# A change to a kernel

A Trainium2 kernel in Tile for eight cores. Each change is traced through the code before it is run; then its result is given, and at the end why.

## The inputs

From the reference program:

~~~python
kernel_name = 'mk_rec_standalone_d1_rec_r8_928428'
~~~

The reference program's inputs, by name, type and shape, before any split over the cores:

~~~text
r_strength: bfloat16 [512, 4, 4]
r_x: bfloat16 [512, 256]
L0_rec_er_W1: bfloat16 [256, 256]
L0_rec_er_b1: bfloat16 [256]
L0_rec_er_g1: bfloat16 [256]
L0_rec_er_be1: bfloat16 [256]
L0_rec_er_W2: bfloat16 [2048, 256]
L0_rec_er_b2: bfloat16 [2048]
L0_rec_ei_W1: bfloat16 [256, 256]
L0_rec_ei_b1: bfloat16 [256]
L0_rec_ei_g1: bfloat16 [256]
L0_rec_ei_be1: bfloat16 [256]
L0_rec_ei_W2: bfloat16 [2048, 256]
L0_rec_ei_b2: bfloat16 [2048]
L0_rec_Wq_r: bfloat16 [512, 512]
L0_rec_bq_r: bfloat16 [512]
L0_rec_Wq_i: bfloat16 [512, 512]
L0_rec_bq_i: bfloat16 [512]
L0_rec_Wk_r: bfloat16 [512, 512]
L0_rec_bk_r: bfloat16 [512]
L0_rec_Wk_i: bfloat16 [512, 512]
L0_rec_bk_i: bfloat16 [512]
L0_rec_Wv_r: bfloat16 [512, 512]
L0_rec_bv_r: bfloat16 [512]
L0_rec_Wv_i: bfloat16 [512, 512]
L0_rec_bv_i: bfloat16 [512]
L0_rec_Wo_r: bfloat16 [512, 512]
L0_rec_bo_r: bfloat16 [512]
L0_rec_Wo_i: bfloat16 [512, 512]
L0_rec_bo_i: bfloat16 [512]
L0_rec_int_Wr: bfloat16 [4, 512, 512]
L0_rec_int_Wi: bfloat16 [4, 512, 512]
L0_rec_meas_Mr: bfloat16 [512, 512]
L0_rec_meas_Mi: bfloat16 [512, 512]
L0_rec_post_W: bfloat16 [512, 512]
L0_rec_post_b: bfloat16 [512]
L0_rec_post_g: bfloat16 [512]
L0_rec_post_be: bfloat16 [512]
~~~

## The kernel

This version passes the check below.

~~~python
import numpy as np
import ml_dtypes
from concourse import mybir
AF = mybir.ActivationFunctionType
OP = mybir.AluOpType
AX = mybir.AxisListType
ET = mybir.EngineType
BF = mybir.dt.bfloat16
F32 = mybir.dt.float32
ALL = ("core_a", "core_b", "hbm")
P = "L0_rec_"
TINY = 2.0 ** -60
LNEXP = "natural_log_exp_and_others"
def input_shard_spec():
    return {"r_x": (ALL, None), "r_strength": (ALL, None, None)}
def _ap(t):
    return t[tuple(slice(None) for _ in t.shape)]
def _consts():
    c = np.zeros((128, 432), np.float32)
    p = np.arange(128)
    c[p, p] = 1.0
    for m in range(64):
        c[m + 64, 128 + m] = 1.0
        c[m, 128 + 64 + m] = -1.0
    c[p, 256 + p % 32] = 1.0
    c[p, 288 + p % 8] = 1.0
    c[p, 296 + p % 64] = 1.0
    c[p, 360 + p % 64] = -1.0
    c[:, 424:432] = np.where(p[:, None] % 8 == np.arange(8)[None], 0.0, -1e30)
    return c.astype(ml_dtypes.bfloat16)
def kernel(tc, ins, outs):
    with tc.manual_schedule(engines={ET.PE, ET.Activation, ET.DVE, ET.SP, ET.Pool}):
        _body(tc, ins, outs)
SEGS = ((0, 2, 256), (1, 4, 128), (3, 4, 128))
QS = ((0, 0, slice(0, 256, 2)), (0, 128, slice(256, 512, 2)), (1, 0, slice(1, 512, 4)), (2, 0, slice(3, 512, 4)))
def _body(tc, ins, outs):
    nc = tc.nc
    I = lambda n: _ap(ins[P + n])
    cdram = nc.inline_tensor(_consts(), "kconsts")
    with tc.sbuf_pool(name="w", bufs=1) as wp, tc.sbuf_pool(name="k", bufs=2) as kp, \
            tc.psum_pool(name="ps", bufs=8) as pp:
        def bank(dt=F32, n=512):
            return pp.tile([128, n], dt, name="bank", tag="bank")
        mm = nc.tensor.matmul
        V, A_, G = nc.vector, nc.scalar, nc.gpsimd
        rowt = wp.tile([1, 2, 256], BF, name="rowt")
        one1 = wp.tile([1, 64], BF, name="one1")
        V.memset(one1[:], 1.0)
        browA = wp.tile([128, 128], BF, name="browA")
        V.memset(browA[:], 0.0)
        zero = wp.tile([128, 512], BF, name="zero")
        V.memset(zero[:], 0.0)
        browB = wp.tile([128, 128], BF, name="browB")
        V.memset(browB[:], 0.0)
        cst = wp.tile([128, 432], BF, name="cst")
        ident = cst[:, 0:128]
        perm = cst[:, 128:256]
        msk = cst[:, 288:296]
        d64 = cst[:, 296:360]
        xn = wp.tile([64, 256], BF, name="xn")
        w1n = wp.tile([128, 2, 2, 256], BF, name="w1n")
        a128 = lambda n: I(n).rearrange("(a b) -> a b", b=128)
        a64 = lambda n: I(n).rearrange("(a b) -> a b", b=64)
        w2T = wp.tile([128, 2, 2, 2048], BF, name="w2T")
        w2n = wp.tile([128, 2, 16, 256], BF, name="w2n")
        G.dma_start(out=cst[:], in_=cdram[:, :])
        nc.sync.dma_start(out=xn[:], in_=_ap(ins["r_x"]))
        A_.dma_start(out=w1n[:, 0], in_=I("er_W1").rearrange("(c p) k -> p c k", p=128))
        nc.sync.dma_start(out=w1n[:, 1], in_=I("ei_W1").rearrange("(c p) k -> p c k", p=128))
        for r, t in enumerate(("er", "ei")):
            G.dma_start(out=rowt[:, r], in_=I(t + "_b1").unsqueeze(0))
        for r, t in enumerate(("er", "ei")):
            for g in range(4):
                nc.sync.dma_start(out=w2n[:, r, 4 * g:4 * g + 4],
                                  in_=I(t + "_W2")[512 * g:512 * g + 512].rearrange("(c p) k -> p c k", p=128))
        for r, t in enumerate(("er", "ei")):
            (A_ if r == 0 else G).dma_start(out=browA[2 * r:2 * r + 2, :], in_=a128(t + "_g1"))
            (A_ if r == 0 else G).dma_start(out=browA[4 + 2 * r:6 + 2 * r, :], in_=a128(t + "_be1"))
        for r, t in enumerate(("er", "ei")):
            (A_ if r == 0 else G).dma_start(out=browA[32 + 16 * r:48 + 16 * r, :], in_=a128(t + "_b2"))
        for o, nm in ((0, "bq"), (8, "bk")):
            for r, t in enumerate(("_r", "_i")):
                G.dma_start(out=browB[o:o + 8, 64 * r:64 * r + 64], in_=a64(nm + t))
        for r, t in enumerate(("_r", "_i")):
            G.dma_start(out=browB[16 + 4 * r:20 + 4 * r, :], in_=a128("bv" + t))
        A_.preload_act_table(AF.Gelu)
        st = wp.tile([128, 2, 4], BF, name="st")
        pbt = wp.tile([128, 3, 256], BF, name="pbt")
        BD = wp.tile([128, 8, 2, 128], BF, name="BD")
        def late_loads():
            for r, t in enumerate(("_r", "_i")):
                for o, nm in ((32, "bq"), (36, "bk")):
                    G.dma_start(out=browB[o + 2 * r:o + 2 * r + 2, :], in_=a128(nm + t)[0:2])
            for r, t in enumerate(("_r", "_i")):
                G.dma_start(out=browB[24 + 4 * r:28 + 4 * r, :], in_=a128("bo" + t))
            G.memset(BD[:], 0.0)
        def later_loads():
            for i in range(2):
                G.dma_start(out=st[64 * i:64 * i + 64],
                            in_=_ap(ins["r_strength"]).rearrange("b (s i) j -> i b s j", i=2)[i])
            for k, t in enumerate(("post_b", "post_g", "post_be")):
                for o in range(2):
                    G.dma_start(out=pbt[64 * o:64 * o + 64, k],
                                in_=I(t)[256 * o:256 * o + 256].unsqueeze(0).broadcast_to([64, 256]))
        wq = {}
        for nm in ("Wq", "Wk", "Wv", "Wo"):
            wq[nm] = wp.tile([128, 2, 4, 512], BF, name=nm)
            for r, t in enumerate(("_r", "_i")):
                nc.sync.dma_start_transpose(out=wq[nm][:, r], in_=I(nm + t))
        iw = []
        for s, (e0, es, w) in enumerate(SEGS):
            iw.append([wp.tile([128, 4, 4, w], BF, name=f"iw{s}{k}") for k in range(2)])
            for k, t in enumerate(("int_Wr", "int_Wi")):
                nc.sync.dma_start_transpose(out=iw[s][k][:].rearrange("p c n e -> p c (n e)"),
                                            in_=I(t).rearrange("n e k -> (n e) k")[e0::es])
        mw = wp.tile([128, 2, 4, 512], BF, name="mw")
        for r, t in enumerate(("meas_Mr", "meas_Mi")):
            nc.sync.dma_start_transpose(out=mw[:, r], in_=I(t))
        pw = wp.tile([128, 4, 512], BF, name="pw")
        nc.sync.dma_start_transpose(out=pw[:], in_=I("post_W"))
        onec = wp.tile([128, 1], BF, name="onec")
        V.memset(onec[:], 1.0)
        e8 = wp.tile([128, 1], F32, name="e8")
        V.memset(e8[:], 1e-8)
        l8 = wp.tile([128, 1], F32, name="l8")
        V.memset(l8[:], float(np.log(0.125)))
        nh = wp.tile([128, 1], F32, name="nh")
        V.memset(nh[:], -0.5)
        tny = wp.tile([128, 1], F32, name="tny")
        V.memset(tny[:], TINY)
        def warm(n, w=512):
            wb = bank()
            for _ in range(n):
                mm(wb[:, 0:w], lhsT=zero[:, 0:128], rhs=zero[:, 0:w], start=True, stop=True)
        def rsqrt_pool(out, in_, eps, sgn=None):
            t = kp.tile([128, 1], F32, name="rsq")
            if sgn is None:
                V.tensor_scalar(t[:], in_, eps, None, OP.add)
            else:
                V.tensor_scalar(t[:], in_, sgn, eps, OP.mult, OP.add)
            G.tensor_tensor(out, t[:], nh[:], OP.pow)
        warm(6)
        tb = bank(BF, 1024)
        for c in range(2):
            nc.tensor.transpose(tb[:, 64 * c:64 * c + 64], xn[:, 128 * c:128 * c + 128], ident[0:64, 0:64])
        xT = wp.tile([128, 2, 64], BF, name="xT")
        V.tensor_copy(xT[:].rearrange("p a b -> p (a b)"), tb[:, 0:128])
        w1T = wp.tile([128, 2, 2, 256], BF, name="w1T")
        for r in range(2):
            tw = bank(BF, 1024)
            for k in range(2):
                for c in range(2):
                    nc.tensor.transpose(tw[:, 256 * k + 128 * c:256 * k + 128 * c + 128],
                                        w1n[:, r, c, 128 * k:128 * k + 128], ident)
            V.tensor_copy(w1T[:, r].rearrange("p a b -> p (a b)"), tw[:, 0:512])
        def w2t(r, g, eng):
            tw = bank(BF, 1024)
            for k in range(2):
                for c in range(4):
                    nc.tensor.transpose(tw[:, 512 * k + 128 * c:512 * k + 128 * c + 128],
                                        w2n[:, r, 4 * g + c, 128 * k:128 * k + 128], ident)
            if eng is None:
                A_.copy(w2T[:, r, 0, 512 * g:512 * g + 512], tw[:, 0:512])
                V.tensor_copy(w2T[:, r, 1, 512 * g:512 * g + 512], tw[:, 512:1024])
            else:
                eng(w2T[:, r, :, 512 * g:512 * g + 512], tw[:].rearrange("p (k m) -> p k m", k=2))
        hp = bank()
        for r in range(2):
            mm(hp[64 * r:64 * r + 64, 0:256], lhsT=one1[:], rhs=rowt[:, r], start=True, stop=False)
        for r in range(2):
            for k in range(2):
                mm(hp[64 * r:64 * r + 64, 0:256], lhsT=xT[:, k, :], rhs=w1T[:, r, k, :], start=False, stop=(k == 1))
        bs = kp.tile([128, 6], F32, name="bs")
        mv = kp.tile([128, 2], F32, name="mv")
        V.bn_stats(bs[:], hp[:, 0:256])
        V.bn_aggr(mv[:], bs[:])
        rst = kp.tile([128, 1], F32, name="rst")
        rsqrt_pool(rst[:], mv[:, 1:2], 1e-5)
        late_loads()
        w2t(0, 0, A_.copy)
        w2t(0, 1, V.tensor_copy)
        bps = bank(BF, 1024)
        nc.tensor.transpose(bps[:, 0:128], browA[:], ident)
        bcA = wp.tile([128, 64], F32, name="bcA")
        xh = wp.tile([128, 256], BF, name="xh")
        V.tensor_scalar(xh[:], hp[:, 0:256], mv[:, 0:1], rst[:], OP.subtract, OP.mult)
        V.tensor_copy(bcA[:], bps[:, 0:64])
        w2t(0, 2, A_.copy)
        w2t(0, 3, V.tensor_copy)
        tp = bank(BF, 1024)
        for c in range(2):
            nc.tensor.transpose(tp[:, 128 * c:128 * c + 128], xh[:, 128 * c:128 * c + 128], ident)
        hT = wp.tile([128, 2, 2, 64], BF, name="hT")
        for r in range(2):
            for c in range(2):
                A_.activation(hT[:, r, c, :], tp[:, 128 * c + 64 * r:128 * c + 64 * r + 64], AF.Gelu,
                              bias=bcA[:, 4 + 2 * r + c:5 + 2 * r + c], scale=bcA[:, 2 * r + c:2 * r + c + 1])
        sT = wp.tile([128, 2, 4, 256], BF, name="sT")
        def sproj(r):
            sps = [bank(), bank()]
            vec = (r,)
            for hb in range(2):
                for cc in range(2):
                    if hb not in vec:
                        a = 32 + 16 * r + 2 * hb + cc
                        sel = ident[:, a:a + 13:4].unsqueeze(1).unsqueeze(3).broadcast_to([128, 8, 4, 8])
                        mm(sps[hb][:, 256 * cc:256 * cc + 256], lhsT=browA[:], rhs=sel, start=(cc == 0), stop=False,
                           skip_group_check=True)
            for n, hb in ((0, 0), (0, 1), (1, 0), (1, 1), (2, 0), (2, 1), (3, 0), (3, 1)):
                for cc in range(2):
                    o = sps[hb][:, 256 * cc:256 * cc + 256].rearrange("p (g n b) -> p n g b", g=8, n=4)[:, n]
                    m0 = n * 512 + (2 * hb + cc) * 128
                    for k in range(2):
                        mm(o, lhsT=w2T[:, r, k, m0:m0 + 128], rhs=hT[:, r, k, :],
                           start=(hb in vec and k == 0 and n == 0 and cc == 0), stop=(k == 1), skip_group_check=True)
                if r == 0 and (n, hb) == (1, 1):
                    w2t(1, 2, V.tensor_copy)
                if n == 3:
                    dst = sT[:, r, 2 * hb:2 * hb + 2, :]
                    if hb in vec:
                        for cc in range(2):
                            a = 32 + 16 * r + 2 * hb + cc
                            V.tensor_tensor(dst[:, cc].rearrange("p (g n b) -> p g n b", g=8, n=4),
                                            sps[hb][:, 256 * cc:256 * cc + 256].rearrange(
                                                "p (g n b) -> p g n b", g=8, n=4),
                                            bcA[:, a:a + 13:4].unsqueeze(1).unsqueeze(3).broadcast_to([128, 8, 4, 8]),
                                            OP.add)
                    else:
                        A_.copy(dst.rearrange("p a b -> p (a b)"), sps[hb][:])
        w2t(1, 0, V.tensor_copy)
        w2t(1, 1, A_.copy)
        sproj(0)
        w2t(1, 3, V.tensor_copy)
        sproj(1)
        bpb = bank(BF, 1024)
        nc.tensor.transpose(bpb[:, 0:128], browB[:], ident)
        bcB = wp.tile([128, 40], F32, name="bcB")
        V.tensor_copy(bcB[:], bpb[:, 0:40])
        S = wp.tile([128, 2, 2, 128], BF, name="S")
        avg = wp.tile([128, 2, 64], F32, name="avg")
        def build_s():
            G.tensor_tensor(S[:].rearrange("p a c (j b) -> p (a c j) b", b=64),
                            st[:].rearrange("p a j -> p (a j)").unsqueeze(2).broadcast_to([128, 8, 64]),
                            d64.unsqueeze(1).broadcast_to([128, 8, 64]), OP.mult)
            G.tensor_scalar(avg[:], d64.unsqueeze(1).broadcast_to([128, 2, 64]), 1.0 / 512, None, OP.mult)
        qT = wp.tile([128, 8, 256], BF, name="qT")
        qP = wp.tile([128, 8, 256], BF, name="qP")
        kT = wp.tile([128, 8, 256], BF, name="kT")
        vv = wp.tile([128, 2, 2, 512], BF, name="vv")
        def proj(nm, dst, bo, hp_, eng):
            ps = bank()
            for q in range(2):
                h = 2 * hp_ + q
                for k in range(4):
                    for r in range(2):
                        mm(ps[64 * r:64 * r + 64, 256 * q:256 * q + 256], lhsT=wq[nm][:, r, k, 64 * h:64 * h + 64],
                           rhs=sT[:, r, k, :], start=(k == 0), stop=(k == 3))
            if eng == 0:
                for q in range(2):
                    h = 2 * hp_ + q
                    A_.activation(dst[:, h, :], ps[:, 256 * q:256 * q + 256], AF.Identity, bias=bcB[:, bo + h:bo + h + 1])
            else:
                V.tensor_tensor(dst[:, 2 * hp_:2 * hp_ + 2, :], ps[:].rearrange("p (a b) -> p a b", a=2),
                                bcB[:, bo + 2 * hp_:bo + 2 * hp_ + 2].unsqueeze(2).broadcast_to([128, 2, 256]), OP.add)
            return ps
        def qturn(hs):
            V.tensor_copy(qP[0:64, hs, :], qT[64:128, hs, :])
            V.tensor_scalar(qP[64:128, hs, :], qT[0:64, hs, :], -1.0, None, OP.mult)
        def pair(nm, dst, r, b0, engs):
            ps = bank()
            for p in range(2):
                for k in range(4):
                    mm(ps[:, 256 * p:256 * p + 256], lhsT=wq[nm][:, r, k, 128 * p:128 * p + 128], rhs=sT[:, r, k, :],
                       start=(p == 0 and k == 0), stop=(k == 3), skip_group_check=True)
            b0 += 2 * r
            for o in range(2):
                sl = slice(64 * o, 64 * o + 64)
                if engs[o] == 0:
                    for p in range(2):
                        A_.activation(dst[64 * r:64 * r + 64, 2 * p + o, :], ps[sl, 256 * p:256 * p + 256], AF.Identity,
                                      bias=bcB[sl, b0 + p:b0 + p + 1])
                else:
                    V.tensor_tensor(dst[64 * r:64 * r + 64, o:4:2, :], ps[sl].rearrange("p (a b) -> p a b", a=2),
                                    bcB[sl, b0:b0 + 2].unsqueeze(2).broadcast_to([64, 2, 256]), OP.add)
        def scores(hc):
            sc = bank()
            mm(sc[:], lhsT=ident,
               rhs=cst[:, 424:432].unsqueeze(1).broadcast_to([128, 64, 8]), start=True, stop=False,
               skip_group_check=True)
            for a in range(2):
                lq = (qT, qP)[a]
                for hh in range(4):
                    h = 4 * hc + hh
                    for t in range(2):
                        c0 = 256 * a + 32 * (2 * hh + t)
                        for j in range(4):
                            g = 128 * t + 32 * j
                            mm(sc[32 * j:32 * j + 32, c0:c0 + 32],
                               lhsT=lq[:, h, g:g + 32], rhs=kT[:, h, g:g + 32], start=False, stop=True,
                               skip_group_check=True)
            return sc
        def softmax_ops(hc, sc):
            red = kp.tile([128, 64], F32, name="red")
            m2 = kp.tile([128, 32], F32, name="m2")
            mg = kp.tile([128, 8, 4], F32, name="mg")
            mx = kp.tile([128, 8], F32, name="mx")
            sm = kp.tile([128, 8], F32, name="sm")
            wt = kp.tile([128, 8, 4], BF, name="wt")
            we = kp.tile([128, 8, 32], BF, name="we")
            wT = kp.tile([128, 8, 32], BF, name="wT")
            def bd(j, eng):
                o = BD[32 * j:32 * j + 32, 4 * hc:4 * hc + 4, :, 32 * j:32 * j + 32].rearrange("p h t f -> p (h t) f")
                eng(o, wT[32 * j:32 * j + 32])
            return dict(
                red=lambda: V.tensor_reduce(red[:], sc[:].rearrange("p (g b) -> p g b", b=8), AX.X, OP.max),
                sq=lambda: V.tensor_tensor(red[:], red[:], red[:], OP.mult),
                m2=lambda: V.tensor_tensor(m2[:], red[:, 0:32], red[:, 32:64], OP.add),
                ln=lambda: A_.activation(m2[:], m2[:], AF.Ln, bias=e8[:]),
                mag=lambda: A_.activation(mg[:].rearrange("p a b -> p (a b)"), m2[:], AF.Exp, bias=l8[:], scale=0.5),
                mx=lambda: V.tensor_reduce(mx[:], mg[:], AX.X, OP.max),
                sub=lambda: V.tensor_tensor(mg[:], mg[:], mx[:].unsqueeze(2).broadcast_to([128, 8, 4]), OP.subtract),
                exp=lambda: A_.activation(mg[:], mg[:], AF.Exp),
                sum=lambda: V.tensor_reduce(sm[:], mg[:], AX.X, OP.add),
                rec=lambda: V.reciprocal(sm[:], sm[:]),
                wt=lambda: V.tensor_tensor(wt[:], mg[:], sm[:].unsqueeze(2).broadcast_to([128, 8, 4]), OP.mult),
                we=lambda: V.tensor_tensor(we[:].rearrange("p a (b c) -> p (a b) c", c=8),
                                           wt[:].rearrange("p a b -> p (a b)").unsqueeze(2).broadcast_to([128, 32, 8]),
                                           msk.unsqueeze(1).broadcast_to([128, 32, 8]), OP.mult),
                tr=lambda: V.transpose(wT[:].rearrange("p a b -> p (a b)"), we[:].rearrange("p a b -> p (a b)")),
                bd0=lambda: [bd(j, V.tensor_copy) for j in range(2)],
                bd1=lambda: [bd(j, V.tensor_copy) for j in range(2, 4)],
                bdx=lambda: [bd(j, e) for j, e in enumerate((V.tensor_copy, G.tensor_copy, V.tensor_copy, G.tensor_copy))],
                bdm=lambda: [bd(j, e) for j, e in enumerate((V.tensor_copy, V.tensor_copy, A_.copy, G.tensor_copy))],
            )
        def steps(ops, names):
            for n in names.split():
                ops[n]()
        def vproj(t, r, eng):
            ps = bank()
            for k in range(4):
                mm(ps[:], lhsT=sT[:, r, k, 128 * t:128 * t + 128], rhs=wq["Wv"][:, r, k, :], start=(k == 0), stop=(k == 3))
            (A_.copy if eng == 0 else V.tensor_copy)(vv[:, t, r, :], ps[:])
        oT = [wp.tile([128, 4, 256], BF, name=f"oT{r}") for r in range(2)]
        def attn_out(hc, r, obs):
            for cc in range(2):
                ob = obs[r, cc] = bank()
                for t in range(2):
                    for par in range(2):
                        h = 4 * hc + 2 * cc + par
                        mm(ob[64 * par:64 * par + 64, 128 * t:128 * t + 128],
                           lhsT=vv[:, t, r, 64 * h:64 * h + 64], rhs=BD[:, h, t, :], start=True, stop=True)
        def out_evac(hc, r, cc, ob, eng):
            b = bcB[:, 16 + 4 * r + 2 * hc + cc:17 + 4 * r + 2 * hc + cc]
            if eng == 0:
                A_.activation(oT[r][:, 2 * hc + cc, :], ob[:, 0:256], AF.Identity, bias=b)
            else:
                V.tensor_scalar(oT[r][:, 2 * hc + cc, :], ob[:, 0:256], b, None, OP.add)
        aT = [wp.tile([128, 4, 4, 2, 32], BF, name=f"aT{r}") for r in range(3)]
        wops = {}
        def wo(hc, r, ep):
            if hc == 0:
                wops[r, ep] = bank()
            ps = wops[r, ep]
            for e2 in range(2):
                ec = 2 * ep + e2
                o = ps[:, 256 * e2:256 * e2 + 256].rearrange("p (n g f) -> p g n f", n=4, g=8)
                for c in (2 * hc, 2 * hc + 1):
                    mm(o, lhsT=wq["Wo"][:, r, c, 128 * ec:128 * ec + 128], rhs=oT[r][:, c, :],
                       start=(c == 0 and e2 == 0), stop=(c == 3), skip_group_check=True)
            if hc == 1:
                b0 = 24 + 4 * r + 2 * ep
                dst = aT[r][:, 2 * ep:2 * ep + 2].rearrange("p e n t f -> p e (n t f)")
                if r == 1:
                    for e2 in range(2):
                        A_.activation(dst[:, e2], ps[:, 256 * e2:256 * e2 + 256], AF.Identity,
                                      bias=bcB[:, b0 + e2:b0 + e2 + 1])
                else:
                    V.tensor_tensor(dst, ps[:].rearrange("p (e f) -> p e f", e=2),
                                    bcB[:, b0:b0 + 2].unsqueeze(2).broadcast_to([128, 2, 256]), OP.add)
        def neg(ep):
            V.tensor_scalar(aT[2][:, 2 * ep:2 * ep + 2].rearrange("p e n t f -> p (e n t f)"),
                            aT[1][:, 2 * ep:2 * ep + 2].rearrange("p e n t f -> p (e n t f)"), -1.0, None, OP.mult)
        RI = [None] * 4
        def integ(q_, w):
            s, c0, _ = QS[q_]
            if RI[q_] is None:
                RI[q_] = bank()
            kq = [(k, q) for k in range(4) for q in range(2)]
            if q_ == 0:
                kq = [(k + 2 * g, q) for g in range(2) for q in (1, 0) for k in range(2)]
            for i, (k, q) in enumerate(kq):
                a = aT[((0, 2), (1, 0))[q][w]]
                for n in range(4):
                    h, f = 64 * (n % 2), 256 * q + 128 * (n // 2)
                    mm(RI[q_][h:h + 64, f:f + 128], lhsT=a[:, k, n].rearrange("p t f -> p (t f)"),
                       rhs=iw[s][w][:, k, n, c0:c0 + 128], start=(w == 0 and i == 0 and n < 2),
                       stop=(w == 1 and k == 3), skip_group_check=True)
        class Quarter:
            def __init__(self, i):
                self.i = i
                self.sq = wp.tile([128, 2, 256], BF, name=f"sqr{i}")
                self.rib = wp.tile([128, 2, 256], BF, name=f"rib{i}")
                self.m2 = wp.tile([128, 256], BF, name=f"mq{i}")
                self.lg = wp.tile([128, 256], F32, name=f"lg{i}")
                self.rv = wp.tile([128, 256], BF, name=f"rv{i}")
                self.z = wp.tile([128, 256], BF, name=f"z{i}")
                self.u = wp.tile([128, 2, 256], BF, name=f"u{i}")
                self.c = wp.tile([128, 2, 256], BF, name=f"c{i}")
            def sq3(self):
                A_.activation(self.sq[:].rearrange("p q f -> p (q f)"), RI[self.i][:], AF.Square)
                V.tensor_tensor(self.m2[:], self.sq[:, 0], self.sq[:, 1], OP.add)
                A_.copy(self.rib[:].rearrange("p q f -> p (q f)"), RI[self.i][:])
            def sqr(self, rib_act):
                A_.activation(self.sq[:].rearrange("p q f -> p (q f)"), RI[self.i][:], AF.Square)
                V.tensor_tensor(self.m2[:], self.sq[:, 0], self.sq[:, 1], OP.add)
                (A_.copy if rib_act else V.tensor_copy)(self.rib[:].rearrange("p q f -> p (q f)"), RI[self.i][:])
            def lnexp(self):
                G.tensor_scalar(self.z[:], self.m2[:], 0.0, None, OP.is_equal)
                A_.activation(self.lg[:], self.m2[:], AF.Ln, bias=tny[:])
                A_.activation(self.rv[:], self.lg[:], AF.Exp, scale=-0.5)
            def unit(self):
                V.tensor_tensor(self.u[:], self.rib[:], self.rv[:].unsqueeze(1).broadcast_to([128, 2, 256]), OP.mult)
            def mix_u(self):
                self.A = bank()
                av = self.A[:].rearrange("p (q d e) -> p q d e", q=2, d=2)
                for d in range(2):
                    for i in range(2):
                        mm(av[:, :, d], lhsT=S[:, i, d], rhs=self.u[:, :, 128 * i:128 * i + 128],
                           start=(d == 0 and i == 0), stop=(i == 1), skip_group_check=True)
            def mix_z(self, zsep=False):
                self.C = bank()
                for d in range(2):
                    for i in range(2):
                        mm(self.C[:, 128 * d:128 * d + 128], lhsT=S[:, i, d], rhs=self.z[:, 128 * i:128 * i + 128],
                           start=(d == 0 and i == 0), stop=(zsep and i == 1), skip_group_check=True)
            def vsum(self):
                V.tensor_tensor(self.rv[:], self.c[:, 0], self.c[:, 1], OP.add)
                V.tensor_tensor(self.rv[:], self.C[:, 0:256], self.rv[:], OP.add)
            def dots(self):
                V.tensor_tensor(self.c[:].rearrange("p q f -> p (q f)"), self.A[:],
                                self.u[:].rearrange("p q f -> p (q f)"), OP.mult)
            def mix_split(self):
                self.Ad = [bank(), bank()]
                self.Cd = [bank(), bank()]
                for d in range(2):
                    for i in range(2):
                        mm(self.Ad[d][:, 0:256].rearrange("p (q e) -> p q e", q=2), lhsT=S[:, i, d],
                           rhs=self.u[:, :, 128 * i:128 * i + 128], start=(i == 0), stop=(i == 1))
                for d in range(2):
                    for i in range(2):
                        mm(self.Cd[d][:, 0:128], lhsT=S[:, i, d], rhs=self.z[:, 128 * i:128 * i + 128],
                           start=(i == 0), stop=False, skip_group_check=True)
            def dots_split(self, d):
                f = slice(128 * d, 128 * d + 128)
                V.tensor_tensor(self.c[:, :, f], self.Ad[d][:, 0:256].rearrange("p (q e) -> p q e", q=2),
                                self.u[:, :, f], OP.mult)
            def dsum_split(self, d):
                f = slice(128 * d, 128 * d + 128)
                for q in range(2):
                    mm(self.Cd[d][:, 0:128], lhsT=ident, rhs=self.c[:, q, f], start=False, stop=(q == 1),
                       skip_group_check=True)
            def weigh_split(self, d):
                V.tensor_tensor(tq[:, d, :, QS[self.i][2]], self.rib[:, :, 128 * d:128 * d + 128],
                                self.Cd[d][:, 0:128].unsqueeze(1).broadcast_to([128, 2, 128]), OP.mult)
            def dsum(self):
                for q in range(2):
                    mm(self.C[:, 0:256], lhsT=ident, rhs=self.c[:, q], start=False, stop=(q == 1), skip_group_check=True)
            def ccopy(self):
                A_.copy(self.rv[:], self.C[:, 0:256])
            def weigh(self, eng, copied=False, qs=(0, 1)):
                out = tq[:, :, :, QS[self.i][2]].rearrange("p t q e -> p q t e")
                cv = (self.rv[:] if copied else self.C[:, 0:256]).rearrange("p (t e) -> p t e", t=2)
                for q in qs:
                    eng.tensor_tensor(out[:, q], self.rib[:, q].rearrange("p (t e) -> p t e", t=2), cv, OP.mult)
        tq = wp.tile([128, 2, 2, 512], BF, name="tq")
        def tail():
            sps = [bank(), bank()]
            s3 = wp.tile([128, 4, 3, 64], BF, name="s3")
            for cp in range(2):
                v = sps[cp][:, 0:256].rearrange("p (c k b) -> p c k b", c=2, k=2)
                for cc in range(2):
                    for q in range(2):
                        for i in range(2):
                            e = 128 * (2 * cp + cc)
                            mm(v[:, cc, q, :], lhsT=tq[:, i, q, e:e + 128], rhs=d64, start=(i == 0), stop=(i == 1))
                (V.tensor_copy if cp == 0 else A_.copy)(s3[:, 2 * cp:2 * cp + 2, 1:3], v)
            for cp in range(2):
                V.tensor_scalar(s3[:, 2 * cp:2 * cp + 2, 0], s3[:, 2 * cp:2 * cp + 2, 2], -1.0, None, OP.mult)
            warm(1)
            ssq = wp.tile([128, 4, 2, 64], BF, name="ssq")
            V.tensor_tensor(ssq[:], s3[:, :, 1:3], s3[:, :, 1:3], OP.mult)
            amp = wp.tile([128, 4, 64], BF, name="amp")
            po = bank()
            npb = bank()
            mps = [bank(), bank()]
            for op_ in range(2):
                mp = mps[op_]
                for w, k in ((0, 1), (1, 0)):
                    for d in range(4):
                        for o2 in range(2):
                            oc = 2 * op_ + o2
                            mm(mp[:, 128 * o2:128 * o2 + 128], lhsT=mw[:, w, d, 128 * oc:128 * oc + 128],
                               rhs=s3[:, d, k:k + 2].rearrange("p q b -> p (q b)"),
                               start=(w == 0 and d == 0 and o2 == 0), stop=(w == 1 and d == 3), skip_group_check=True)
            for d in range(4):
                for q in range(2):
                    for o in range(2):
                        mm(npb[64 * o:64 * o + 64, 0:1], lhsT=ssq[:, d, q, :], rhs=onec[:],
                           start=(d == 0 and q == 0), stop=(d == 3 and q == 1))
            msq = [kp.tile([128, 2, 2, 64], F32, name="msq") for _ in range(2)]
            ma = [kp.tile([128, 2, 64], F32, name="ma") for _ in range(2)]
            def msquare(op_):
                A_.activation(msq[op_][:].rearrange("p o q b -> p (o q b)"), mps[op_][:, 0:256], AF.Square)
                V.tensor_tensor(ma[op_][:], msq[op_][:, :, 0, :], msq[op_][:, :, 1, :], OP.add)
            def mroot(op_):
                A_.activation(amp[:, 2 * op_:2 * op_ + 2], ma[op_][:], AF.Exp, scale=0.5)
            msquare(0)
            A_.activation(ma[0][:], ma[0][:], AF.Ln, bias=tny[:])
            msquare(1)
            mroot(0)
            A_.activation(ma[1][:], ma[1][:], AF.Ln, bias=tny[:])
            mroot(1)
            A_.preload_act_table(AF.Gelu)
            rn = kp.tile([128, 1], F32, name="rn")
            rsqrt_pool(rn[:], npb[:, 0:1], 1e-8)
            am_ = bank()
            av_ = avg[:].rearrange("p a b -> p (a b)")
            for k in range(4):
                for o in range(2):
                    mm(po[64 * o:64 * o + 64, 0:256], lhsT=amp[:, k, :], rhs=pw[:, k, 256 * o:256 * o + 256],
                       start=(k == 0), stop=(k == 3))
            warm(2)
            y = kp.tile([128, 256], F32, name="y")
            sums = kp.tile([128, 2], F32, name="sums")
            V.scalar_tensor_tensor(y[:], po[:, 0:256], rn[:], pbt[:, 0, :], OP.mult, OP.add, accum_out=sums[:, 0:1])
            y2 = kp.tile([128, 256], F32, name="y2")
            V.scalar_tensor_tensor(y2[:], y[:], 1.0 / 512, y[:], OP.mult, OP.mult, accum_out=sums[:, 1:2])
            mm(am_[:, 0:1], lhsT=av_, rhs=sums[:, 0:1], start=True, stop=True)
            m2 = kp.tile([128, 1], F32, name="m2")
            A_.activation(m2[:], am_[:, 0:1], AF.Square)
            me = kp.tile([128, 1], F32, name="me")
            A_.mul(me[:], am_[:, 0:1], -1.0)
            oth = kp.tile([128, 1], F32, name="oth")
            for o in range(2):
                V.tensor_scalar(oth[64 * o:64 * o + 64], sums[64 - 64 * o:128 - 64 * o, 1:2], 1e-5, None, OP.add)
            nv = kp.tile([128, 1], F32, name="nv")
            V.scalar_tensor_tensor(nv[:], oth[:], sums[:, 1:2], m2[:], OP.add, OP.subtract)
            rs2 = kp.tile([128, 1], F32, name="rs2")
            G.tensor_tensor(rs2[:], nv[:], nh[:], OP.pow)
            V.scalar_tensor_tensor(y[:], y[:], me[:], pbt[:, 1, :], OP.add, OP.mult)
            V.scalar_tensor_tensor(y[:], y[:], rs2[:], pbt[:, 2, :], OP.mult, OP.add)
            return y
        pair("Wq", qT, 0, 32, (0, 0))
        later_loads()
        build_s()
        pair("Wq", qT, 1, 32, (0, 1))
        qturn(slice(0, 4))
        proj("Wq", qT, 0, 2, 0)
        proj("Wq", qT, 0, 3, 1)
        qturn(slice(4, 8))
        pair("Wk", kT, 0, 36, (0, 1))
        pair("Wk", kT, 1, 36, (0, 1))
        A_.preload_act_table_set(LNEXP)
        proj("Wk", kT, 8, 2, 1)
        sc0 = scores(0)
        s0 = softmax_ops(0, sc0)
        steps(s0, "red sq m2 ln mag")
        proj("Wk", kT, 8, 3, 1)
        steps(s0, "mx sub exp")
        vproj(0, 1, 0)
        sc1 = scores(1)
        s1 = softmax_ops(1, sc1)
        steps(s0, "sum rec")
        steps(s1, "red")
        steps(s0, "wt")
        steps(s1, "sq m2")
        steps(s0, "we tr bdx")
        vproj(1, 1, 0)
        steps(s1, "ln mag")
        vproj(0, 0, 0)
        steps(s1, "mx sub exp")
        vproj(1, 0, 0)
        steps(s1, "sum rec wt")
        ob0 = {}
        attn_out(0, 1, ob0)
        out_evac(0, 1, 0, ob0[1, 0], 0)
        out_evac(0, 1, 1, ob0[1, 1], 1)
        warm(1)
        attn_out(0, 0, ob0)
        steps(s1, "we tr bdm")
        wo(0, 1, 0)
        out_evac(0, 0, 0, ob0[0, 0], 0)
        wo(0, 1, 1)
        out_evac(0, 0, 1, ob0[0, 1], 1)
        ob1 = {}
        for r in (1, 0):
            attn_out(1, r, ob1)
            for cc in range(2):
                out_evac(1, r, cc, ob1[r, cc], cc)
        wo(0, 0, 0)
        wo(0, 0, 1)
        wo(1, 1, 0)
        wo(1, 0, 0)
        wo(1, 1, 1)
        wo(1, 0, 1)
        neg(0)
        neg(1)
        Q = [Quarter(i) for i in range(4)]
        integ(0, 0)
        integ(0, 1)
        Q[0].sqr(False)
        Q[0].lnexp()
        Q[0].unit()
        integ(1, 0)
        integ(1, 1)
        Q[1].sqr(False)
        Q[1].lnexp()
        integ(2, 0)
        Q[1].unit()
        integ(2, 1)
        Q[0].mix_u()
        Q[0].mix_z(True)
        Q[0].dots()
        Q[2].sqr(True)
        Q[2].lnexp()
        Q[0].vsum()
        Q[0].weigh(G, True)
        integ(3, 0)
        integ(3, 1)
        Q[2].unit()
        Q[1].mix_u()
        Q[2].mix_u()
        Q[1].mix_z()
        Q[2].mix_z()
        Q[3].sq3()
        Q[1].dots()
        Q[3].lnexp()
        Q[2].dots()
        warm(1, 128)
        Q[1].dsum()
        Q[1].ccopy()
        Q[1].weigh(G, True)
        Q[2].dsum()
        Q[2].ccopy()
        Q[3].unit()
        Q[3].mix_split()
        Q[2].weigh(G, True, qs=(1,))
        Q[3].dots_split(0)
        Q[3].dots_split(1)
        Q[2].weigh(V, qs=(0,))
        warm(1, 128)
        Q[3].dsum_split(0)
        Q[3].dsum_split(1)
        warm(2)
        Q[3].weigh_split(0)
        Q[3].weigh_split(1)
        yo = wp.tile([128, 256], BF, name="yo")
        every = wp.tile([128, 8, 256], BF, name="every")
        ov = _ap(outs[0]).rearrange("(r b) (o f) -> o b r f", r=8, o=2)
        parts = [slice(32 * i, 32 * i + 32) for i in range(4)]
        with tc.collective(replica_groups=[list(range(8))], shared_outs=[every[p] for p in parts], sems=len(parts)) as cc:
            y = tail()
            A_.activation(yo[:], y[:], AF.Gelu)
            for i, p in enumerate(parts):
                cc.remote_dma_broadcast_einops(every[p], yo[p], remote_sem=cc.sems[i], repeat="R p f -> S p R f")
            for i, p in enumerate(parts):
                cc.wait_inc(cc.sems[i], 16, acquire=[every[p]])
        for i, p in enumerate(parts):
            (nc.sync if i % 2 == 0 else A_).dma_start(out=ov[p.start // 64, p.start % 64:p.start % 64 + p.stop - p.start],
                                                      in_=every[p])
~~~

## The check

Each version is built for the chip and then run in the instruction-level simulator with its race detector on. The run must end, and the outputs must be finite and agree with the reference within bounds. A version can fail by a data race, a semaphore race, a deadlock, NaN or inf, wrong values, a read of memory that it has not written, or a refusal by the build. The simulator fills memory that was never written with NaN and refuses most reads of bytes that still belong to an earlier tile. Tile gives a tile its slot at its first write; tiles of one tag take their slots in the order in which the code first writes them, while other ready work may be reordered; a deadlock over slots is found when the kernel is built.

## Change 1, to the kernel above

~~~diff
--- before.py
+++ after.py
@@ -37,7 +37,7 @@
     nc = tc.nc
     I = lambda n: _ap(ins[P + n])
     cdram = nc.inline_tensor(_consts(), "kconsts")
-    with tc.sbuf_pool(name="w", bufs=1) as wp, tc.sbuf_pool(name="k", bufs=2) as kp, \
+    with tc.sbuf_pool(name="w", bufs=1) as wp, tc.sbuf_pool(name="k", bufs=1) as kp, \
             tc.psum_pool(name="ps", bufs=8) as pp:
         def bank(dt=F32, n=512):
             return pp.tile([128, n], dt, name="bank", tag="bank")
@@ -414,8 +414,9 @@
                 A_.activation(self.sq[:].rearrange("p q f -> p (q f)"), RI[self.i][:], AF.Square)
                 V.tensor_tensor(self.m2[:], self.sq[:, 0], self.sq[:, 1], OP.add)
                 (A_.copy if rib_act else V.tensor_copy)(self.rib[:].rearrange("p q f -> p (q f)"), RI[self.i][:])
+            def isz(self):
+                G.tensor_scalar(self.z[:], self.m2[:], 0.0, None, OP.is_equal)
             def lnexp(self):
-                G.tensor_scalar(self.z[:], self.m2[:], 0.0, None, OP.is_equal)
                 A_.activation(self.lg[:], self.m2[:], AF.Ln, bias=tny[:])
                 A_.activation(self.rv[:], self.lg[:], AF.Exp, scale=-0.5)
             def unit(self):
@@ -476,14 +477,16 @@
         def tail():
             sps = [bank(), bank()]
             s3 = wp.tile([128, 4, 3, 64], BF, name="s3")
+            sv = [p[:, 0:256].rearrange("p (c k b) -> p c k b", c=2, k=2) for p in sps]
+            for i in range(2):
+                for cp in range(2):
+                    for cc in range(2):
+                        for q in range(2):
+                            e = 128 * (2 * cp + cc)
+                            mm(sv[cp][:, cc, q, :], lhsT=tq[:, i, q, e:e + 128], rhs=d64,
+                               start=(i == 0 and cc == 0 and q == 0), stop=(i == 1), skip_group_check=True)
             for cp in range(2):
-                v = sps[cp][:, 0:256].rearrange("p (c k b) -> p c k b", c=2, k=2)
-                for cc in range(2):
-                    for q in range(2):
-                        for i in range(2):
-                            e = 128 * (2 * cp + cc)
-                            mm(v[:, cc, q, :], lhsT=tq[:, i, q, e:e + 128], rhs=d64, start=(i == 0), stop=(i == 1))
-                (V.tensor_copy if cp == 0 else A_.copy)(s3[:, 2 * cp:2 * cp + 2, 1:3], v)
+                (V.tensor_copy if cp == 0 else A_.copy)(s3[:, 2 * cp:2 * cp + 2, 1:3], sv[cp])
             for cp in range(2):
                 V.tensor_scalar(s3[:, 2 * cp:2 * cp + 2, 0], s3[:, 2 * cp:2 * cp + 2, 2], -1.0, None, OP.mult)
             warm(1)
@@ -492,34 +495,38 @@
             amp = wp.tile([128, 4, 64], BF, name="amp")
             po = bank()
             npb = bank()
-            mps = [bank(), bank()]
-            for op_ in range(2):
-                mp = mps[op_]
+            ocs = ((0, 1), (2,), (3,))
+            mps = [bank() for _ in ocs]
+            for g, oc_ in enumerate(ocs):
                 for w, k in ((0, 1), (1, 0)):
                     for d in range(4):
-                        for o2 in range(2):
-                            oc = 2 * op_ + o2
-                            mm(mp[:, 128 * o2:128 * o2 + 128], lhsT=mw[:, w, d, 128 * oc:128 * oc + 128],
+                        for x, oc in enumerate(oc_):
+                            mm(mps[g][:, 128 * x:128 * x + 128], lhsT=mw[:, w, d, 128 * oc:128 * oc + 128],
                                rhs=s3[:, d, k:k + 2].rearrange("p q b -> p (q b)"),
-                               start=(w == 0 and d == 0 and o2 == 0), stop=(w == 1 and d == 3), skip_group_check=True)
+                               start=(w == 0 and d == 0 and x == 0), stop=(w == 1 and d == 3), skip_group_check=True)
             for d in range(4):
                 for q in range(2):
                     for o in range(2):
                         mm(npb[64 * o:64 * o + 64, 0:1], lhsT=ssq[:, d, q, :], rhs=onec[:],
                            start=(d == 0 and q == 0), stop=(d == 3 and q == 1))
-            msq = [kp.tile([128, 2, 2, 64], F32, name="msq") for _ in range(2)]
-            ma = [kp.tile([128, 2, 64], F32, name="ma") for _ in range(2)]
-            def msquare(op_):
-                A_.activation(msq[op_][:].rearrange("p o q b -> p (o q b)"), mps[op_][:, 0:256], AF.Square)
-                V.tensor_tensor(ma[op_][:], msq[op_][:, :, 0, :], msq[op_][:, :, 1, :], OP.add)
-            def mroot(op_):
-                A_.activation(amp[:, 2 * op_:2 * op_ + 2], ma[op_][:], AF.Exp, scale=0.5)
+            msq = [kp.tile([128, len(o), 2, 64], F32, name=f"msq{g}") for g, o in enumerate(ocs)]
+            ma = [kp.tile([128, len(o), 64], F32, name=f"ma{g}") for g, o in enumerate(ocs)]
+            def msquare(g):
+                A_.activation(msq[g][:].rearrange("p o q b -> p (o q b)"), mps[g][:, 0:128 * len(ocs[g])], AF.Square)
+                V.tensor_tensor(ma[g][:], msq[g][:, :, 0, :], msq[g][:, :, 1, :], OP.add)
+            def mlog(g):
+                A_.activation(ma[g][:], ma[g][:], AF.Ln, bias=tny[:])
+            def mroot(g):
+                A_.activation(amp[:, ocs[g][0]:ocs[g][-1] + 1], ma[g][:], AF.Exp, scale=0.5)
             msquare(0)
-            A_.activation(ma[0][:], ma[0][:], AF.Ln, bias=tny[:])
             msquare(1)
+            mlog(0)
+            msquare(2)
+            mlog(1)
             mroot(0)
-            A_.activation(ma[1][:], ma[1][:], AF.Ln, bias=tny[:])
+            mlog(2)
             mroot(1)
+            mroot(2)
             A_.preload_act_table(AF.Gelu)
             rn = kp.tile([128, 1], F32, name="rn")
             rsqrt_pool(rn[:], npb[:, 0:1], 1e-8)
@@ -547,9 +554,11 @@
             V.scalar_tensor_tensor(nv[:], oth[:], sums[:, 1:2], m2[:], OP.add, OP.subtract)
             rs2 = kp.tile([128, 1], F32, name="rs2")
             G.tensor_tensor(rs2[:], nv[:], nh[:], OP.pow)
-            V.scalar_tensor_tensor(y[:], y[:], me[:], pbt[:, 1, :], OP.add, OP.mult)
-            V.scalar_tensor_tensor(y[:], y[:], rs2[:], pbt[:, 2, :], OP.mult, OP.add)
-            return y
+            yg = kp.tile([128, 256], BF, name="yg")
+            V.scalar_tensor_tensor(yg[:], y[:], me[:], pbt[:, 1, :], OP.add, OP.mult)
+            yf = kp.tile([128, 256], BF, name="yf")
+            V.scalar_tensor_tensor(yf[:], yg[:], rs2[:], pbt[:, 2, :], OP.mult, OP.add)
+            return yf
         pair("Wq", qT, 0, 32, (0, 0))
         later_loads()
         build_s()
@@ -562,32 +571,37 @@
         pair("Wk", kT, 1, 36, (0, 1))
         A_.preload_act_table_set(LNEXP)
         proj("Wk", kT, 8, 2, 1)
-        sc0 = scores(0)
-        s0 = softmax_ops(0, sc0)
+        proj("Wk", kT, 8, 3, 1)
+        s0 = softmax_ops(0, scores(0))
+        s1 = softmax_ops(1, scores(1))
         steps(s0, "red sq m2 ln mag")
-        proj("Wk", kT, 8, 3, 1)
-        steps(s0, "mx sub exp")
         vproj(0, 1, 0)
-        sc1 = scores(1)
-        s1 = softmax_ops(1, sc1)
-        steps(s0, "sum rec")
-        steps(s1, "red")
-        steps(s0, "wt")
-        steps(s1, "sq m2")
-        steps(s0, "we tr bdx")
+        steps(s1, "red sq")
+        steps(s0, "mx")
+        steps(s1, "m2")
+        steps(s0, "sub")
+        steps(s1, "ln")
+        steps(s0, "exp")
+        steps(s1, "mag")
         vproj(1, 1, 0)
-        steps(s1, "ln mag")
+        steps(s0, "sum")
+        steps(s1, "mx")
+        steps(s0, "rec")
+        steps(s1, "sub exp")
+        steps(s0, "wt we")
         vproj(0, 0, 0)
-        steps(s1, "mx sub exp")
+        steps(s1, "sum")
+        steps(s0, "tr")
+        steps(s1, "rec")
+        steps(s0, "bdx")
         vproj(1, 0, 0)
-        steps(s1, "sum rec wt")
+        steps(s1, "wt we")
         ob0 = {}
         attn_out(0, 1, ob0)
         out_evac(0, 1, 0, ob0[1, 0], 0)
         out_evac(0, 1, 1, ob0[1, 1], 1)
-        warm(1)
         attn_out(0, 0, ob0)
-        steps(s1, "we tr bdm")
+        steps(s1, "tr bdm")
         wo(0, 1, 0)
         out_evac(0, 0, 0, ob0[0, 0], 0)
         wo(0, 1, 1)
@@ -609,11 +623,13 @@
         integ(0, 0)
         integ(0, 1)
         Q[0].sqr(False)
+        Q[0].isz()
         Q[0].lnexp()
         Q[0].unit()
         integ(1, 0)
         integ(1, 1)
         Q[1].sqr(False)
+        Q[1].isz()
         Q[1].lnexp()
         integ(2, 0)
         Q[1].unit()
@@ -622,36 +638,37 @@
         Q[0].mix_z(True)
         Q[0].dots()
         Q[2].sqr(True)
+        Q[2].isz()
         Q[2].lnexp()
         Q[0].vsum()
         Q[0].weigh(G, True)
         integ(3, 0)
+        Q[1].mix_u()
+        Q[1].mix_z(True)
+        Q[2].unit()
+        Q[1].dots()
+        Q[1].vsum()
+        Q[1].weigh(G, True)
         integ(3, 1)
-        Q[2].unit()
-        Q[1].mix_u()
         Q[2].mix_u()
-        Q[1].mix_z()
         Q[2].mix_z()
+        warm(1)
         Q[3].sq3()
-        Q[1].dots()
+        Q[2].dots()
         Q[3].lnexp()
-        Q[2].dots()
-        warm(1, 128)
-        Q[1].dsum()
-        Q[1].ccopy()
-        Q[1].weigh(G, True)
+        Q[3].isz()
         Q[2].dsum()
         Q[2].ccopy()
+        Q[2].weigh(G, True)
+        warm(1)
         Q[3].unit()
         Q[3].mix_split()
-        Q[2].weigh(G, True, qs=(1,))
         Q[3].dots_split(0)
         Q[3].dots_split(1)
-        Q[2].weigh(V, qs=(0,))
         warm(1, 128)
         Q[3].dsum_split(0)
         Q[3].dsum_split(1)
-        warm(2)
+        warm(1)
         Q[3].weigh_split(0)
         Q[3].weigh_split(1)
         yo = wp.tile([128, 256], BF, name="yo")
~~~

### Trace

1. The hunks, in order.
- `kp` goes from `bufs=2` to `bufs=1`. Every tag in that pool (`rsq`, `bs`, `mv`, `red`, `m2`, `mg`, `mx`, `sm`, `wt`, `we`, `wT`, `rn`, `y` and so on) has one slot.
- `lnexp` loses its `is_equal` line, which becomes `isz` on Pool, writing `self.z`.
- `tail` runs `i` outermost over the two `sps` banks, with one `start` per bank.
- `mps` becomes three banks over `ocs`, and `msq`/`ma` get tags `msq0..2`, `ma0..2`. `mlog` is new.
- The end of `tail` writes `yg` and `yf` (BF16, `kp`) instead of `y`.
- The attention section computes both score banks first and interleaves the steps of `s0` and `s1`; one `warm(1)` goes and `vproj` calls move.
- The quarter section adds `isz()` calls, moves Q1's mixing between `integ(3, 0)` and `integ(3, 1)`, gives Q1 `mix_z(True)` and `vsum`, and changes Q2's weighing and the warm-ups.

2. `sps` starts. The order is i=0: cp0 (cc0,q0) start, then cp0 (0,1), (1,0), (1,1) without it, then the same for cp1; i=1 accumulates everywhere. Regions are 64 fp32 columns each, 256 per bank. The first matmul clears the bank's bits, as the Trainium skill's PSUM page describes for `first_mm`; the three following regions of i=0 find clear bits and overwrite. At i=1 all four add. The two cps are different banks, so neither clear touches the other. This closes.

3. `mps` with `ocs = ((0, 1), (2,), (3,))`. Group 0 uses columns 0..255, groups 1 and 2 columns 0..127. Start is at w=0, d=0, x=0; x=1 lands on clear bits. `msquare(g)` reads `128 * len(ocs[g])` columns into `[128, len, 2, 64]`: 256 or 128 elements, matching. `amp[:, 0:2]`, `[2:3]`, `[3:4]` cover all four chunks before `po` reads them. Values agree.

4. PSUM slots in `tail`: first writes run sps0, sps1, warm, mps0, mps1, mps2, npb, po, then warm and `am_`. `sps` is released after the s3 copies and warm after its matmul, so eight slots suffice without a wait that looks forward.

5. Does any quarter read `z` before it is written? Q0, Q1 and Q2 call `isz()` right after `sqr`. Q3 calls `isz()` after `lnexp`, still before `mix_split`. `m2` is written inside `sqr`/`sq3`. Each `z` is written under that name first.

6. Q1 with `mix_z(True)`: C gets stop at i=1, then `vsum` adds `c[:,0] + c[:,1]` into `rv` and then C. One PSUM input per VectorE instruction, legal. `rv` was last read by `Q[1].unit()`, earlier in code. `weigh(G, True)` reads `rib` and `rv`, both SBUF. Q2's `weigh(G, True)` does both q by default, after `ccopy`. RI3 stays open across Q1.A and Q1.C, which are separate banks. Closed.

7. `yg`/`yf`: `yg` reads `y`, `me`, `pbt`; `yf` reads `yg`, `rs2`, `pbt`; `A_.activation(yo[:], y[:], AF.Gelu)` receives `yf`. Shapes are [128,256]; BF16 SBUF outputs are legal. Different names, so no slot is shared with `y`.

8. The one-slot pool outside the softmax. `rsq` is first used at the hp statistics and again in `tail`; the first tile's last read, the `G.tensor_tensor` pow, is far before. `m2` in `tail` follows both softmax `m2` tiles. `y`, `y2`, `sums` are one tile each. None waits on later code.

9. The softmax tags. `softmax_ops` is called twice, so `red`, `m2`, `mg`, `mx`, `sm`, `wt`, `we`, `wT` each have two tiles for one slot, s0's first. For each tag the question is whether s1's first write comes after s0's last access in code.
- `red`: s0 ends at `m2`; s1's `red` follows. Good.
- `m2`: s0 ends at `mag`; s1's `m2` comes after. Good.
- `mx`: s0 ends at `sub`; s1's `mx` comes after. Good.
- `sm`: s0 ends at `wt`; s1's `sum` comes after. Good.
- `wt`: s0 ends at `we`; s1's `wt` comes after. Good.
- `we`: s0 ends at `tr`; s1's `we` comes after. Good.
- `wT`: s0 ends at `bdx`; s1's `tr` comes after. Good.
- `mg`: s1's first write is `mag`, in `steps(s1, "mag")`. s0's accesses still to come are `sum` (`V.tensor_reduce(sm[:], mg[:], ...)`) and `wt` (`V.tensor_tensor(wt[:], mg[:], ...)`). This one does not close.

10. Following `mg`. Activation's order is s0 ln, s0 mag, s1 ln, s0 exp, s1 mag. s1 `mag` needs the only `mg` slot, held by s0's tile until s0 `wt` on VectorE completes.

VectorE's order after s1 `m2` and s0 `sub` is s0 `sum`, s1 `mx`, s0 `rec`, s1 `sub`, s0 `wt`. s0 `sum` can run after s0 `exp`. s1 `mx` reads `mg[:]` of s1, which s1 `mag` writes. So s1 `mx` waits for s1 `mag`, s1 `mag` waits for the slot, the slot waits for s0 `wt`, and s0 `wt` stands behind s1 `mx` on VectorE.

11. Could VectorE take s0 `rec` and s0 `wt` ahead of s1 `mx`? The body runs under `tc.manual_schedule(engines={ET.PE, ET.Activation, ET.DVE, ET.SP, ET.Pool})`, which names both engines of the cycle, so the code's order is what is issued. The Trainium skill's tensor engine page says ScalarE and VectorE queues are strict FIFO, so the hardware does not overtake either. Only a scheduler that still reordered DVE would escape, as s0 `rec` and s0 `wt` need nothing from s1.

Before the change, with two slots, s1's `mg` would have had its own.

12. Weighing. Matmul flags, banks, shapes, new names and the moved quarter code close. The single-slot `mg` tag under the interleaved softmax gives a closed wait cycle, present on every run that keeps program order. It is a slot cycle, so the forecast is a deadlock found while the kernel is built, before any value is computed.

Verdict before the run: it deadlocks (chance of passing: 5 in 100).

### Result

The version deadlocked.

~~~text
concourse.bass_interp.DeadlockException: Deadlock detected!
Tile mg_703 (needed by I-727, InstActivation from kernel.py::319) is waiting for a slot of tag 'mg' (without tag= or offset=, a tile's tag is its name) of pool 'k' (bufs=1); all of that tag's slots are held by mg_629.
If the tiles on a line above must be live at the same time, raise bufs= for their tag or give some of them another tag.
Core 0, ins I-733, InstTensorCopy from kernel.py::342 deadlocked waiting for instruction I-727, InstActivation from kernel.py::319 to start in instruction I-733
Core 0, ins I-735, InstTensorReduce from kernel.py::320 deadlocked waiting for instruction I-727, InstActivation from kernel.py::319 to complete in instruction I-735
Core 0, ins I-736, InstReciprocal from kernel.py::324 deadlocked waiting for instruction I-735, InstTensorReduce from kernel.py::320 to start in instruction I-736
Core 0, ins I-737, InstTensorTensor from kernel.py::321 deadlocked waiting for instruction I-735, InstTensorReduce from kernel.py::320 to complete in instruction I-737
Core 0, ins I-737, InstTensorTensor from kernel.py::321 deadlocked waiting for instruction I-727, InstActivation from kernel.py::319 to complete in instruction I-737
Core 0, ins I-737, InstTensorTensor from kernel.py::321 deadlocked waiting for instruction I-736, InstReciprocal from kernel.py::324 to start in instruction I-737
Core 0, ins I-738, InstActivation from kernel.py::322 deadlocked waiting for instruction I-737, InstTensorTensor from kernel.py::321 to complete in instruction I-738
Core 0, ins I-738, InstActivation from kernel.py::322 deadlocked waiting for instruction I-727, InstActivation from kernel.py::319 to complete in instruction I-738
Core 0, ins I-738, InstActivation from kernel.py::322 deadlocked waiting for instruction I-733, InstTensorCopy from kernel.py::342 to start in instruction I-738
Core 0, ins I-739, InstTensorTensor from kernel.py::325 deadlocked waiti
~~~

## Trying a fix

Step 10 found this cycle: I-727 is s1 `mag` wanting `mg_703`, `mg_629` is s0's tile, and I-735, I-736, I-737 are s1 `mx`, s0 `rec`, s1 `sub`. The message is cut at I-739, s0 `wt`. `mg` needs one slot per `hc`; the other tags close with one.

~~~diff
--- before.py
+++ after.py
@@ -303,5 +303,5 @@
             red = kp.tile([128, 64], F32, name="red")
             m2 = kp.tile([128, 32], F32, name="m2")
-            mg = kp.tile([128, 8, 4], F32, name="mg")
+            mg = kp.tile([128, 8, 4], F32, name=f"mg{hc}")
             mx = kp.tile([128, 8], F32, name="mx")
             sm = kp.tile([128, 8], F32, name="sm")
~~~

Tags `mg0` and `mg1` give each call its own slot, so s1 `mag` no longer waits for s0 `wt`, and the interleaving and `bufs=1` stay. The cost is 128 bytes per partition. For every other softmax tag, s0's last use precedes s1's first write in code. The moved quarter work and the three `mps` banks were hidden behind the build failure, but their bank counts stay within eight, so a pass is expected. Chance of passing: 90 in 100.

The patched version passed the check.

The run confirms that a separate slot for each half's `mg` removes the deadlock, and that the seven other softmax tags work with one slot each. It passed in the simulator and was not run on a chip. The patch cures the fault for the check. It gives up only part of the saving from `bufs=1`, 128 bytes per partition, and keeps the interleave. The moved quarter code and the three `mps` banks passed together, not each alone.

## Why change 1 failed

The rule comes from the message: without `tag=` or `offset=`, a tile's tag is its name, and tiles of one tag share that tag's slots, here as many as the pool's `bufs`. When all of a tag's slots are held, the next tile's first write therefore waits for the last access of a tile that holds one. It closes a cycle if that last access can only come after an instruction that itself waits for this first write, such as a reader of the new tile that stands earlier on the same engine. Before the change, `bufs=2` gave the second `mg` its own slot, and `steps(s0, "wt")` also stood before `steps(s1, "ln mag")`.

On a chip. The build stops while the instructions are being ordered, so no program exists and nothing reaches a chip.

The trace in hindsight. The forecast was right, by the right cause. Step 9 decided it: of the eight tags it compared, only `mg` has s1's first write before s0's last access; step 10 closed the cycle through s1's `mx`. Step 11's doubt, whether VectorE might take s0's `rec` and `wt` ahead of s1's `mx`, is settled: in the message I-736, s0's `rec`, waits for I-735, s1's `mx`, to start, so the code's order on VectorE was kept. The patched version keeps the diff's other changes, the seven other single-slot softmax tags included, so its pass in the simulator bears out the clearances in steps 2 to 9.

To carry over. When a change lowers a pool's `bufs`, or moves the uses of tiles that share a tag, compare for each tag the first write of a tile that needs a reused slot with the last access of the tile that holds it. If the last access comes later in the code, follow the data waits and the engine order between them: it is a deadlock only if that access in turn waits for the first write.
